# A change to a kernel

A Trainium2 kernel in raw Bass. Each change is traced through the code before it is run; then its result is given, and at the end why.

## The inputs

From the reference program:

~~~python
kernel_name = 'mk_gps_d2_gnn_r8_21a7ee'
~~~

The reference program's inputs, by name, type and shape:

~~~text
x: float32 [1250, 512]
src: int32 [20000]
dst: int32 [20000]
edge_attr_8: float32 [20000, 8]
L0_gnn_ln_g: float32 [512]
L0_gnn_ln_b: float32 [512]
L0_gnn_Wq: float32 [512, 512]
L0_gnn_bq: float32 [512]
L0_gnn_Wk: float32 [512, 512]
L0_gnn_bk: float32 [512]
L0_gnn_Wv: float32 [512, 512]
L0_gnn_bv: float32 [512]
L0_gnn_W1: float32 [512, 512]
L0_gnn_b1: float32 [512]
L0_gnn_W2: float32 [512, 512]
L0_gnn_b2: float32 [512]
L0_mix_Wqkv: float32 [1536, 512]
L0_mix_Wout: float32 [512, 512]
L0_mix_bout: float32 [512]
L0_ffn_Wg: float32 [512, 8]
L0_ffn_bg: float32 [8]
L0_ffn_W1: float32 [8, 512, 256]
L0_ffn_b1: float32 [8, 256]
L0_ffn_W2: float32 [8, 256, 512]
L0_ffn_b2: float32 [8, 512]
L1_gnn_W1l: float32 [512, 512]
L1_gnn_b1l: float32 [512]
L1_gnn_W1r: float32 [512, 512]
L1_gnn_W2l: float32 [512, 512]
L1_gnn_b2l: float32 [512]
L1_gnn_W2r: float32 [512, 512]
L1_gnn_ln1_w: float32 [512]
L1_gnn_ln1_b: float32 [512]
L1_gnn_ln2_w: float32 [512]
L1_gnn_ln2_b: float32 [512]
L1_mix_Wq: float32 [512, 512]
L1_mix_Wk: float32 [512, 512]
L1_mix_Wv: float32 [512, 512]
L1_mix_Wo: float32 [512, 512]
L1_mix_bo: float32 [512]
L1_mix_proj: float32 [266, 64]
L1_ffn_Wg: float32 [512, 16]
L1_ffn_bg: float32 [16]
L1_ffn_We: float32 [16, 512, 512]
L1_ffn_be: float32 [16, 512]
~~~

## The kernel

This version passes the check below. Parts that the changes do not touch are left out, as marked.

~~~python
from collections import namedtuple
from contextlib import ExitStack
import concourse.bass as bass
from concourse import mybir
import numpy as np
P = 128
N = 1250
D = 512
E = 20000
H = 8
HD = D // H
NT = 10
NP = NT * P
LAST = N - (NT - 1) * P
# ... lines 15 to 23 left out
M = 266
# ... lines 25 to 27 left out
SCALE = float(HD) ** -0.5
# ... lines 29 to 39 left out
def constants():
# ... lines 41 to 54 left out
    c[:, 648:650] = (i[:, None] // HD) == np.arange(2)[None, :]
    c[:, 656:784] = (i[:, None] // HD) == (i[None, :] // HD)
# ... lines 57 to 59 left out
class Build:
# ... lines 61 to 63 left out
    def over(self, name, new, shape, dt=F32, words=0):
        return self.nc.alloc_sbuf_tensor_at(f"s{self.stage}_{new}", shape, dt, offset=self.where[name] + 4 * words)
# ... lines 66 to 80 left out
    def semaphore(self, name):
        self.held.append(self.nc.alloc_semaphore(name))
# ... lines 83 to 90 left out
class Filler:
    def __init__(self, pe, banks, full, free):
        self.pe, self.banks, self.full, self.free, self.n = pe, banks, full, free, 0
    def take(self):
        n, k = self.n, len(self.banks)
        self.n += 1
        if n >= k:
            self.pe.wait_ge(self.free, n - k + 1)
        return self.banks[n % k]
    def done(self, ins):
        ins.then_inc(self.full, 1)
class Emptier:
    def __init__(self, eng, banks, full, free):
        self.eng, self.banks, self.full, self.free, self.n = eng, banks, full, free, 0
    def take(self):
        self.n += 1
        self.eng.wait_ge(self.full, self.n)
        return self.banks[(self.n - 1) % len(self.banks)]
    def done(self, ins):
        ins.then_inc(self.free, 1)
    def all_done(self):
        self.eng.wait_ge(self.free, self.n)
def product(nc, dst, lhs, rhs, first=True, last=True):
    for i, (x, y) in enumerate(zip(lhs, rhs)):
# ... lines 115 to 123 left out
    dst = fill.take()
    for t in range(nt):
        last = nc.tensor.transpose(dst[:, t * P:(t + 1) * P], rows[:, t0 + t, c * P:(c + 1) * P], ident)
    fill.done(last)
class Norm:
# ... lines 129 to 149 left out
    def apply(self, out, rows, t):
        return self.nc.scalar.activation(out[:, t, :], rows[:, t, :], ACT.Identity, scale=self.ln[:, 1, t:t + 1],
                                         bias=self.ln[:, 2, t:t + 1])
class RowNorm:
# ... lines 154 to 170 left out
    def apply(self, act, out, rows, n):
        act.wait_ge(self.ready_sem, n + 1)
        return self.nc.scalar.activation(out, rows, ACT.Identity, scale=self.ln[:, n % 4, 2:3], bias=self.ln[:, n % 4, 3:4])
# ... lines 174 to 177 left out
def prepare(b, top):
# ... lines 179 to 183 left out
    b.cols = psb("cols", [P, 28])
# ... lines 185 to 200 left out
    with ExitStack() as ctx:
# ... lines 202 to 211 left out
        pad = b.over("xn_rows", "pad", [P, ST // 4, RW])
# ... lines 213 to 217 left out
        lnb = b.over("hist", "lnb", [P, KC, P])
# ... lines 219 to 221 left out
        bias = sb("bias", [P, 2, D])
# ... lines 223 to 226 left out
        before = sb("before", [EP, EP], BF16)
        picks = [sb(f"pick{i}", [EP, 3, WB]) for i in range(2)]
        hilo = b.over("pick0", "hilo", [EP, 2, ET], I32)
# ... lines 230 to 233 left out
        bank = [ps(f"bank{i}", [P, D]) for i in range(8)]
# ... lines 235 to 246 left out
        def _(sp):
# ... lines 248 to 253 left out
            sp.dma_start(b.cols[:, :], a["c_cols"]).then_inc(s.gb_in, 16)
# ... lines 255 to 260 left out
            sp.dma_start(bias[:, 0, :], bcast(a[PROJ[0][1]])).then_inc(w_in[0], 16)
# ... lines 262 to 264 left out
            sp.dma_start(bias[:, 1, :], bcast(a[PROJ[1][1]])).then_inc(w_in[1], 16)
            for i in range(3):
                for j in range(NT):
                    n = i * NT + j
                    sp.wait_ge(s.kv_sb, n + 1)
                    if n == NT - 1:
                        sp.dma_start(w[0][:, :, :], row_chunks(a[PROJ[2][0]])).then_inc(w_in[2], 16)
                        sp.dma_start(bias[:, 0, :], bcast(a[PROJ[2][1]])).then_inc(w_in[2], 16)
# ... lines 273 to 295 left out
        def _(act):
            n = [0]
            def take():
                n[0] += 1
                act.wait_ge(s.tp, n[0])
                return bank[(n[0] - 1) % 4]
# ... lines 302 to 316 left out
            for t in range(NT):
                nc.scalar.activation(xn[:, t, :], b.R0[:, t, :], ACT.Identity, scale=ln[:, 1, t:t + 1],
                                     bias=ln[:, 2, t:t + 1]).then_inc(s.xn, 1)
            act.wait_ge(s.gb_in, 16)
            for t0, nt in GRP:
                for c in range(KC):
                    src = take()
                    cols = slice(t0 * P, (t0 + nt) * P)
                    nc.scalar.activation(xgT[:, c, cols], src[:, 0:nt * P], ACT.Copy, scale=b.cols[:, c:c + 1])
                    nc.scalar.activation(b.xnT[:, c, cols], src[:, 0:nt * P], ACT.Copy).then_inc(s.tp_free, 1)
        @block.vector
        def _(dve):
# ... lines 329 to 336 left out
            for part in range(4):
                t = slice(part * QT, (part + 1) * QT)
# ... lines 339 to 404 left out
            def project(i, t):
# ... lines 406 to 408 left out
                if t < 0:
                    dve.wait_ge(w_in[i], 32)
                    v.tensor_tensor(bias[:, i % 2, :], src[:, :], bias[:, i % 2, :], ALU.add).then_inc(s.mm_free, 1)
# ... lines 412 to 416 left out
                v.scalar_tensor_tensor(out=kvs[:, j % 4, :], in0=src[:, :], scalar=ln[:, 4, t:t + 1],
                                       in1=bias[:, i % 2, :], op0=ALU.mult, op1=ALU.add).then_inc(s.kv_sb, 1)
# ... lines 419 to 427 left out
            v.tensor_copy(lnb[:, :, :], b.cols[:, KC:2 * KC].unsqueeze(2).broadcast_to([P, KC, P])).then_inc(s.lnb, 1)
# ... lines 429 to 440 left out
            def take():
                n[0] += 1
                if n[0] > 4:
                    pe.wait_ge(s.tp_free, n[0] - 4)
                return bank[(n[0] - 1) % 4]
# ... lines 446 to 504 left out
def linear_attention(b, top):
    nc, a, cst = b.nc, b.a, b.cst
    ident = cst[:, 0:128]
    with ExitStack() as ctx:
        sb, ps, s = b.tools(ctx, "fa fa_free fd fd_free kmax kexp qsub qexp qn v_in krow qT_in ctx_in cv ca "
# ... lines 510 to 523 left out
        oh_hi = b.over("krow", "dst_hi", [P, ET * HB], BF16)
        oh_lo = b.over("krow", "dst_lo", [P, ET, LB], BF16, ET * HB // 2)
# ... lines 526 to 531 left out
        bank = [ps(f"bank{i}", [P, D]) for i in range(8)]
# ... lines 533 to 553 left out
        def _(pe):
# ... lines 555 to 614 left out
            for m in range(KC):
                pe.wait_ge(s.ctx_in, m + 1)
# ... lines 617 to 622 left out
        def _(act):
# ... lines 624 to 635 left out
            for m in range(KC):
                act.wait_ge(s.kmax, m + 1)
                nc.scalar.activation(kT[:, m, 0:N], kT[:, m, 0:N], ACT.Exp, bias=nmax[:, m:m + 1],
                                     accum_out=ksum[:, m:m + 1]).then_inc(s.kexp, 1)
            for t in range(NT):
                act.wait_ge(s.qsub, t + 1)
                nc.scalar.activation(q[:, t, :], q[:, t, :], ACT.Exp).then_inc(s.qexp, 1)
# ... lines 643 to 660 left out
        def _(dve):
# ... lines 662 to 674 left out
            each = lambda x: x.unsqueeze(2).broadcast_to([P, H, HD])
# ... lines 676 to 694 left out
            for m in range(KC):
                dve.wait_ge(s.fd, NT + m + 1)
                nc.vector.scalar_tensor_tensor(out=cx[:, m, :], in0=bank[4 + (NT + m) % 4][:, 0:P], scalar=rsum[:, m:m + 1],
                                               in1=cst[:, 656:784], op0=ALU.mult, op1=ALU.mult).then_inc(s.ctx_in, 1)
# ... lines 699 to 816 left out
def edge_softmax(b, top):
    nc, cst = b.nc, b.cst
    G = ST // 16
    with ExitStack() as ctx:
# ... lines 821 to 826 left out
        T = sb("T", [P, G, P])
# ... lines 828 to 835 left out
        bank = [ps(f"sb{i}", [P, D]) for i in range(8)]
# ... lines 837 to 917 left out
        def _(act):
# ... lines 919 to 924 left out
            nc.scalar.activation(W[:, :, :], W[:, :, :], ACT.Exp).then_inc(s.tpw, 1)
            act.wait_ge(s.tpw, 1)
def edge_sums(b, top):
    nc = b.nc
    with ExitStack() as ctx:
# ... lines 930 to 932 left out
        made, used, oh_s = (s.made0, s.made1), (s.used0, s.used1), (s.oh0, s.oh1)
# ... lines 934 to 962 left out
        def _(dve):
            link = chain(dve, s.cv)
            nc.vector.memset(zeros[:, :], 0.0).then_inc(s.zeroed, 1)
            def split(k):
                part = slice(k * PART, (k + 1) * PART)
# ... lines 968 to 973 left out
            for t in range(ST):
# ... lines 975 to 977 left out
                if u:
                    dve.wait_ge(used[i], u)
# ... lines 980 to 983 left out
                nc.vector.tensor_tensor(vw[i][:, :].rearrange("p (h d) -> p h d", h=H),
                                        vbuf[t % VB][:, :].rearrange("p (h d) -> p h d", h=H),
                                        W[:, t, :].unsqueeze(2).broadcast_to([P, H, HD]), ALU.mult).then_inc(made[i], 1)
        @block.tensor
        def _(pe):
            pe.wait_ge(s.zeroed, 1)
            at = bounds(b, pe)
            for j in range(NT):
# ... lines 992 to 997 left out
                with pe.Fori(at[j], at[j + 1]) as u:
                    for i in range(2):
# ... lines 1000 to 1007 left out
                        nc.tensor.matmul(V[:, :], ohf[i][:, :], vw[i][:, :], start=False, stop=False,
                                         skip_group_check=True).then_inc(used[i], 1)
# ... lines 1010 to 1028 left out
def attention_out(b, top):
    nc, a = b.nc, b.a
    ident = b.cst[:, 0:128]
    with ExitStack() as ctx:
# ... lines 1033 to 1035 left out
        bias = sb("bias", [P, 2, D])
        rden = sb("rden", [P, NT, H])
        norm = Norm(nc, sb, "x1")
        bank = [ps(f"bank{i}", [P, D]) for i in range(8)]
# ... lines 1040 to 1042 left out
        def _(sp):
# ... lines 1044 to 1046 left out
            sp.dma_start(bias[:, 0, :], bcast(a["L0_gnn_b2"])).then_inc(s.b_in, 16)
            sp.dma_start(bias[:, 1, :], bcast(a["L0_mix_bout"])).then_inc(s.b_in, 16)
        @block.gpsimd
        def _(pool):
            link = chain(pool, s.cp)
            pool.wait_ge(s.b_in, 32)
            link(nc.gpsimd.tensor_tensor(bias[:, 0, :], bias[:, 0, :], bias[:, 1, :], ALU.add))
            for t in range(NT):
                nc.gpsimd.tensor_tensor(R0[:, t, :], R0[:, t, :], bias[:, 0, :], ALU.add).then_inc(s.biased, 1)
        @block.vector
        def _(dve):
# ... lines 1058 to 1063 left out
            for t in range(NT):
                v.tensor_tensor(vals[:, t, :].rearrange("p (h d) -> p h d", h=H), vals[:, t, :].rearrange("p (h d) -> p h d", h=H),
                                rden[:, t, :].unsqueeze(2).broadcast_to([P, H, HD]), ALU.mult).then_inc(s.normed, 1)
            full = Emptier(dve, bank[4:], s.fd, s.fd_free)
# ... lines 1068 to 1075 left out
        def _(act):
            full = Emptier(act, bank[:4], s.fa, s.fa_free)
# ... lines 1078 to 1083 left out
            for m in range(KC):
                for c0, cw in CH:
                    src = full.take()
                    full.done(nc.scalar.activation(hT[:, m, c0:c0 + cw], src[:, 0:cw], ACT.Identity,
                                                   bias=b.cols[:, 8 + m:9 + m]))
# ... lines 1089 to 1100 left out
        def _(pe):
            fa = Filler(pe, bank[:4], s.fa, s.fa_free)
            fd = Filler(pe, bank[4:], s.fd, s.fd_free)
# ... lines 1104 to 1121 left out
def experts0(b, top):
    nc, a, cst = b.nc, b.a, b.cst
    ident = cst[:, 0:128]
    with ExitStack() as ctx:
# ... lines 1126 to 1142 left out
        bank = [ps(f"bank{i}", [P, D]) for i in range(8)]
        R0, xT = b.R0, b.xnT
        xh, xl = b.over("vals", "xh", [P, KC, NP], F32R), b.over("xnT", "xl", [P, KC, NP], F32R)
# ... lines 1146 to 1172 left out
        def _(pe):
            fa = Filler(pe, bank[:3], s.fa, s.fa_free)
            fd = Filler(pe, bank[3:], s.fd, s.fd_free)
# ... lines 1176 to 1191 left out
            for n, (e, i) in enumerate(ITEMS):
# ... lines 1193 to 1211 left out
        def _(act):
            full = Emptier(act, bank[:3], s.fa, s.fa_free)
# ... lines 1214 to 1216 left out
            nc.scalar.activation(pr[:, :, :], lg[:, :, :], ACT.Exp).then_inc(s.exp_s, 1)
# ... lines 1218 to 1224 left out
            for k in range(2 * len(ITEMS)):
# ... lines 1226 to 1230 left out
                full.done(nc.scalar.activation(g[k % 3][:, 0:cw], src[:, 0:cw], ACT.Gelu_apprx_tanh,
                                               bias=b.cols[:, 12 + 2 * e + k % 2:13 + 2 * e + k % 2]))
# ... lines 1233 to 1236 left out
        def _(dve):
            v = nc.vector
            link = chain(dve, s.cv)
            full = Emptier(dve, bank[3:], s.fd, s.fd_free)
            each = lambda x: x.unsqueeze(2).broadcast_to([P, NT, EXP0])
            col = lambda x: x.broadcast_to([P, NT, EXP0])
            for i, (c0, cw) in enumerate(CH):
# ... lines 1244 to 1277 left out
            for n, (e, i) in enumerate(ITEMS):
# ... lines 1279 to 1295 left out
def sage(b, top):
    nc, a, cst = b.nc, b.a, b.cst
    ident = cst[:, 0:128]
    with ExitStack() as ctx:
# ... lines 1300 to 1308 left out
        bank = [ps(f"bank{i}", [P, D]) for i in range(8)]
        R0, xn, xnT, AT = b.R0, b.vals, b.xnT, b.AT
        A32 = b.over("AT", "A32", [P, NT, NP])
# ... lines 1312 to 1329 left out
        def _(pe):
            fa = Filler(pe, bank[:2], s.fa, s.fa_free)
            fy = Filler(pe, bank[2:5], s.fy, s.fy_free)
            fd = Filler(pe, bank[5:], s.fd, s.fd_free)
# ... lines 1334 to 1363 left out
        def _(act):
            fa = Emptier(act, bank[:2], s.fa, s.fa_free)
            fy = Emptier(act, bank[2:5], s.fy, s.fy_half)
# ... lines 1367 to 1400 left out
        def _(dve):
            v = nc.vector
            link = chain(dve, s.cv)
            fy = Emptier(dve, bank[2:5], s.fy_half, s.fy_free)
            fd = Emptier(dve, bank[5:], s.fd, s.fd_free)
# ... lines 1406 to 1410 left out
                if t == 0:
                    dve.wait_ge(s.b_in, 16 * (layer + 1))
                src = fd.take()
                fd.done(v.tensor_tensor((h, xn)[layer][:, t, :], src[:, :], vec[:, 0, :], ALU.add))
                dve.wait_ge(s.fd_free, fd.n)
                dve.sem_inc(s.z_in, 1)
            for t in range(NT + 3):
                if t < NT:
                    norm.stats(dve, link, R0[:, t, :], t)
                if 1 <= t <= NT:
                    norm.scales(dve, link, t - 1)
                if t >= 3:
                    y_low_and_z(0, t - 3)
            for layer, out in ((0, h), (1, xn)):
                if layer:
                    for t in range(NT):
                        y_low_and_z(1, t)
                dve.wait_ge(s.lnv_in, 32 * (layer + 1))
                for t in range(NT + 3):
                    if t < NT:
                        src = fd.take()
                        fd.done(v.scalar_tensor_tensor(out=out[:, t, :], in0=src[:, :], scalar=rdeg[:, t:t + 1], in1=out[:, t, :],
                                                       op0=ALU.mult, op1=ALU.add))
                        fd.all_done()
                        norm.stats(dve, link, out[:, t, :], NT * (layer + 1) + t)
                    if 1 <= t <= NT:
                        norm.scales(dve, link, NT * (layer + 1) + t - 1)
                    if 2 <= t <= NT + 1:
                        dve.wait_ge(s.hn, layer * NT + t - 1)
                        v.tensor_tensor(out[:, t - 2, :], out[:, t - 2, :], vec[:, 1, :], ALU.mult).then_inc(s.hw, 1)
                    if t >= 3 and layer == 0:
                        dve.wait_ge(s.hb, t - 2)
                        v.scalar_tensor_tensor(out=h[:, t - 3, :], in0=h[:, t - 3, :], scalar=0.0, in1=xn[:, t - 3, :],
                                               op0=ALU.max, op1=ALU.add).then_inc(s.h1, 1)
        @block.gpsimd
        def _(pool):
            for layer, out in ((0, h), (1, xn)):
                pool.wait_ge(s.lnv_in, 32 * (layer + 1))
                for t in range(NT + 1):
                    if t < NT:
                        pool.wait_ge(s.hw, layer * NT + t + 1)
                        nc.gpsimd.tensor_tensor(out[:, t, :], out[:, t, :], vec[:, 2, :], ALU.add).then_inc(s.hb, 1)
                    if t:
                        u = t - 1
                        pool.wait_ge((s.h1, s.hb)[layer], layer * NT + u + 1)
                        if layer:
                            pool.wait_ge(s.mid, u + 1)
                        nc.gpsimd.tensor_tensor(R0[:, u, :], R0[:, u, :], out[:, u, :], ALU.add).then_inc((s.mid, s.x3a)[layer], 1)
def performer(b, top):
    nc, a, cst = b.nc, b.a, b.cst
    ident = cst[:, 0:128]
    EPS = 1e-4
    NORM = float(HD) ** -0.25
    VW = HD + 1
    with ExitStack() as ctx:
        sb, ps, s = b.tools(ctx, "xh xl w_in whs wls p_in p_zero ph pl v_in ones_in bo biased cv "
                                "fs fs_half fs_free fk fk_free sqs sq_used dg_free kin qin "
                                "km km_free gm gx gx_free kbias ek ek_free ekh ekl ctx_in ct ct_half ct_free kb_ps kb_in "
                                "dq dq_free kmx qbias rden scaled tq tq_half tq_free used oq_half oq_free fo fo_free o_in scr")
        T = [P, KC, NP]
        kh, kl = b.over("AT", "kh", T, F32R), b.over("AT", "kl", T, F32R, KC * NP)
        wst = b.over("AT", "wst", [P, KC, D], F32, 2 * KC * NP)
        xh, xl = b.over("vals", "xh", T, F32R), b.over("xnT", "xl", T, F32R)
        VN = NT * H * VW
        sb("v_reg", [P, max(2 * VN, 4 * 3 * D + 2 * 36 * HD)])
        vh, vl = (b.over("v_reg", n, [P, NT, H, VW], F32R, o) for n, o in (("vh", 0), ("vl", VN)))
        qp = [[b.over("v_reg", f"qp{i}{j}", [P, 3, D], F32R, (2 * i + j) * 3 * D) for j in range(2)]
              for i in range(2)]
        cx = [b.over("v_reg", f"cx{j}", [P, 36, HD], F32R, 12 * D + j * 36 * HD) for j in range(2)]
        heads_of = lambda x, cw, i: x[:cw, 12 * i:12 * i + 12, :].rearrange("p (q b) d -> p q b d", b=3)[:, :, 0:3:2, :]
        placed = lambda x, cw, i, h: x[:cw, 12 * i + 3 * (h // 2) + h % 2:12 * i + 3 * (h // 2) + h % 2 + 2, :].rearrange("p b d -> p (b d)")
        for n in ("E0", "E1"):
            sb(n, [P, H * M])
        cT, ks = sb("cT", [P, H, M]), sb("ks", [P, H, M])
        ef, eh, el = ([b.over(r, f"{n}{i}", [P, 4, M], dt, i * 4 * M) for i in range(2)]
                      for r, n, dt in (("E0", "ef", F32), ("E1", "eh", F32R), ("E0", "el", F32R)))
        WH, WL = ([b.over(r, f"{n}{i}", [P, KC, D], F32R) for i, r in enumerate(rs)]
                  for n, rs in (("WH", ("E0", "cT", "E0", "E1")), ("WL", ("E1", "ks", "E1", "cT"))))
        pj = sb("pj", [P, 2, M])
        ph, pl = sb("ph", [P, 2, M], F32R), sb("pl", [P, 2, M], F32R)
        sb("sq_reg", [P, 4 * M])
        sq = [b.over("sq_reg", f"sq{i}", [P, D], F32, i * D) for i in range(2)]
        eq = ef + [b.over("sq_reg", "ef2", [P, 4, M])]
        diag = sb("diag", [P, 2, NT, H])
        kmax, kb, qmax, qb, den, rd = (sb(n, [P, NT, H]) for n in ("kmax", "kb", "qmax", "qb", "den", "rd"))
        g1 = sb("g1", [P, 4])
        gr = sb("gr", [1, 4])
        ones = sb("ones", [P, P])
        scratch = sb("scratch", [P, M])
        bo = b.over("AT", "bo", [P, D], F32, 2 * KC * NP + KC * D)
        bank = [ps(f"bank{i}", [P, D]) for i in range(8)]
        R0 = b.R0
        valid = lambda t: P if t < NT - 1 else LAST
        GH = [(t0, nt, h) for t0, nt in GRP for h in range(H)]
        block = ctx.enter_context(nc.Block())
        @block.sync
        def _(sp):
            W = ("L1_mix_Wv", "L1_mix_Wk", "L1_mix_Wq", "L1_mix_Wo")
            sp.wait_ge(s.p_zero, 1)
            for i in range(2):
                sp.dma_start(pj[i * HD:(i + 1) * HD, i, :], a["L1_mix_projT"]).then_inc(s.p_in, 16)
            for i in range(4):
                if i:
                    sp.wait_ge(s.wls, i)
                sp.dma_start(wst[:, :, :], row_chunks(a[W[i]])).then_inc(s.w_in, 16)
                if i == 0:
                    sp.dma_start(bo[:, :], bcast(a["L1_mix_bo"])).then_inc(s.bo, 16)
        @block.gpsimd
        def _(pool):
            g = nc.gpsimd
            g.memset(pj[:, :, :], 0.0).then_inc(s.p_zero, 1)
            def split(i):
                pool.wait_ge(s.w_in, 16 * (i + 1))
                g.tensor_copy(WH[i][:, :, :], wst[:, :, :]).then_inc(s.whs, 1)
                pool.wait_ge(s.whs, i + 1)
                g.tensor_tensor(WL[i][:, :, :], wst[:, :, :], WH[i][:, :, :], ALU.subtract).then_inc(s.wls, 1)
            split(0)
            split(1)
            pool.wait_ge(s.p_in, 32)
            g.tensor_copy(ph[:, :, :], pj[:, :, :]).then_inc(s.ph, 1)
            pool.wait_ge(s.ph, 1)
            g.tensor_tensor(pl[:, :, :], pj[:, :, :], ph[:, :, :], ALU.subtract).then_inc(s.pl, 1)
            pool.wait_ge(s.bo, 16)
            for t in range(NT):
                g.tensor_tensor(R0[:, t, :], R0[:, t, :], bo[:, :], ALU.add).then_inc(s.biased, 1)
            pool.wait_ge(s.used, 2 * NT)
            split(2)
            for k, (t0, nt, h) in enumerate(GH):
                for t in range(nt):
                    if t == 0:
                        pool.wait_ge(s.rden, k + 1)
                    g.tensor_scalar(eq[k % 3][:, t, :], eq[k % 3][:, t, :], EPS, rd[:, t0 + t, h:h + 1], ALU.add,
                                    ALU.mult).then_inc(s.scaled, 1)
                if k == 2:
                    split(3)
# ... lines 1546 to 1551 stand in the diff
            dg = Filler(pe, bank[7:8], s.sq_used, s.dg_free)
            def transposed(i, x, nsq):
                pe.wait_ge(s.wls, i + 1)
                dst2 = dg.take()
                def squares(k):
                    m, (c0, cw) = k // len(CH), CH[k % len(CH)]
                    pe.wait_ge(s.sqs, nsq + k + 1)
                    for t in range(cw // P):
                        last = nc.tensor.matmul(dst2[:, (c0 // P + t) * H + 2 * m:(c0 // P + t) * H + 2 * m + 2],
                                                sq[k % 2][:, t * P:(t + 1) * P], cst[:, 648:650], start=True, stop=True)
                    last.then_inc(s.sq_used, 1)
                    return last
                for k in range(KC * len(CH)):
                    m, (c0, cw) = k // len(CH), CH[k % len(CH)]
                    dst = fs.take()
                    fs.done(product3(nc, dst[:, 0:cw], chunks(WH[i], m * P, P), chunks(WL[i], m * P, P),
                                     chunks(xh, c0, cw), chunks(xl, c0, cw)))
                    if k:
                        squares(k - 1)
                squares(KC * len(CH) - 1)
            pe.wait_ge(s.wls, 1)
            pe.wait_ge(s.xl, len(CH))
            for t in range(NT):
                dst = fs.take()
                fs.done(product3(nc, dst[:, :], tile(xh, t), tile(xl, t), chunks(WH[0]), chunks(WL[0])))
            transposed(1, None, 0)
# ... lines 1578 to 1588 stand in the diff
            pe.wait_ge(s.gm, 1)
            dst = gx.take()
            gx.done(nc.tensor.transpose(dst[0:1, 0:P], g1[:, 0:1], ident))
            pe.wait_ge(s.gm, 2)
            dst = gx.take()
            gx.done(nc.tensor.matmul(dst[:, 0:1], ones[0:1, :], gr[:, 0:1], start=True, stop=True))
            pe.wait_ge(s.km_free, km.n)
# ... lines 1596 to 1610 stand in the diff
                                last = nc.tensor.matmul(bank[4 + h][:VW, 0:M], x[:valid(u), u, 4 * r + h, :], y[:valid(u), h, :],
                                                        start=(u == 0 and i == 0), stop=(u == NT - 1 and i == 2),
                                                        skip_group_check=True)
                        last.then_inc(s.used, 1)
            pe.wait_ge(s.ctx_in, 8)
            pe.wait_ge(s.ek_free, ek.n)
            ct = Filler(pe, bank[0:3], s.ct, s.ct_free)
            for c0, cw in MC:
                dst = ct.take()
                for h in range(H):
                    last = nc.tensor.transpose(dst[:cw, h * HD:(h + 1) * HD], cT[:HD, h, c0:c0 + cw], ident[:HD, :HD])
                ct.done(last)
            kbf = Filler(pe, bank[4:7], s.kb_ps, s.kb_in)
            for h in range(H):
                dst = kbf.take()
                kbf.done(nc.tensor.matmul(dst[:, 0:M], ones[HD:VW, :], cT[HD:VW, h, :], start=True, stop=True))
            pe.wait_ge(s.ct_free, 3)
            dg.n = 0
            transposed(2, None, KC * len(CH))
            pe.wait_ge(s.qin, 1)
            pe.wait_ge(s.fs_free, fs.n)
            pe.wait_ge(s.kb_in, H)
            pe.wait_ge(s.dg_free, 2)
            dq = Filler(pe, bank[0:3], s.dq, s.dq_free)
            tq = Filler(pe, bank[3:6], s.tq, s.tq_free)
            oq = Filler(pe, bank[6:8], s.used, s.oq_free)
            nq = 0
            def dashes(k, tiles):
                if k < len(GH):
                    t0, nt, h = GH[k]
                    for t in tiles[:max(0, nt - tiles[0])]:
                        dst = dq.take()
                        dq.done(dash3(nc, dst[:, 0:M], t0 + t, h))
            for k in range(len(GH) + 3):
                dashes(k, (0, 1, 2))
                if k >= 3:
                    t0, nt, h = GH[k - 3]
                    pe.wait_ge(s.tq_free, 3 * (k - 2))
                    if h % 2 == 0:
                        pair = oq.take()
                    xs = qp[(k - 3) % 2]
                    ops = [(c, x, i, cw) for c, x in ((cx[0], xs[0]), (cx[1], xs[0]), (cx[0], xs[1])) for i, (_, cw) in enumerate(MC)]
                    for n, (c, x, i, cw) in enumerate(ops):
                        last = nc.tensor.matmul(pair[:, 0:nt * P], placed(c, cw, i, h), x[:cw, i, 0:nt * P], start=(h % 2 == 0 and n == 0),
                                                stop=(h % 2 == 1 and n == len(ops) - 1))
                    last.then_inc(s.used, 1)
                dashes(k, (3,))
                if 2 <= k < len(GH) + 2:
                    t0, nt, h = GH[k - 2]
                    nq += nt
                    pe.wait_ge(s.scaled, nq)
                    for c0, cw in MC:
                        dst = tq.take()
                        for t in range(nt):
                            last = nc.tensor.transpose(dst[:cw, t * P:(t + 1) * P], eq[(k - 2) % 3][:, t, c0:c0 + cw], ident)
                        tq.done(last)
            pe.wait_ge(s.oq_free, oq.n)
            pe.wait_ge(s.wls, 4)
            fo = Filler(pe, bank[0:6], s.fo, s.fo_free)
            for t in range(NT):
                dst = fo.take()
                fo.done(product3(nc, dst[:, :], tile(xh, t), tile(xl, t), chunks(WH[3]), chunks(WL[3])))
        @block.scalar
        def _(act):
            f = nc.scalar.activation
            for c0, cw in CH:
                f(xh[:, :, c0:c0 + cw], b.xnT[:, :, c0:c0 + cw], ACT.Copy).then_inc(s.xh, 1)
            fs = Emptier(act, bank[0:4], s.fs, s.fs_half)
            for t in range(NT):
                src = fs.take()
                fs.done(f(vh[:, t, :, 0:HD], src[:, :].rearrange("p (h d) -> p h d", h=H), ACT.Copy))
            def transposed(nsq):
                for k in range(KC * len(CH)):
                    m, (c0, cw) = k // len(CH), CH[k % len(CH)]
                    src = fs.take()
                    if nsq + k >= 2:
                        act.wait_ge(s.sq_used, nsq + k - 1)
                    f(sq[k % 2][:, 0:cw], src[:, 0:cw], ACT.Square, scale=NORM).then_inc(s.sqs, 1)
                    fs.done(f(kh[:, m, c0:c0 + cw], src[:, 0:cw], ACT.Copy, scale=NORM))
            transposed(0)
            act.wait_ge(s.kbias, 1)
            ek = Emptier(act, bank[0:4], s.ek, s.ek_free)
            for r in range(2):
# ... lines 1694 to 1700 stand in the diff
                act.wait_ge(s.used, (r + 1) * NT)
                for h in range(4):
                    f(cT[:VW, 4 * r + h, :], bank[4 + h][:VW, 0:M], ACT.Copy).then_inc(s.ctx_in, 1)
            ct = Emptier(act, bank[0:3], s.ct, s.ct_half)
            for i, (_, cw) in enumerate(MC):
                src = ct.take()
                ct.done(f(heads_of(cx[0], cw, i), src[:cw, :].rearrange("p (q b d) -> p q b d", q=4, b=2), ACT.Copy))
            kbe = Emptier(act, bank[4:7], s.kb_ps, s.kb_in)
            for h in range(H):
                src = kbe.take()
                kbe.done(f(ks[:, h, :], src[:, 0:M], ACT.Copy))
            transposed(KC * len(CH))
            dq = Emptier(act, bank[0:3], s.dq, s.dq_free)
            tq = Emptier(act, bank[3:6], s.tq, s.tq_half)
            for k in range(len(GH) + 3):
                if k < len(GH):
                    t0, nt, h = GH[k]
                    if k >= 3:
                        act.wait_ge(s.tq, 3 * (k - 2))
                    for t in range(nt):
                        act.wait_ge(s.qbias, dq.n + 1)
                        src = dq.take()
                        dq.done(f(eq[k % 3][:, t, :], src[:, 0:M], ACT.Exp, bias=qb[:, t0 + t, h:h + 1]))
                if k >= 3:
                    t0, nt, h = GH[k - 3]
                    if h % 2:
                        act.wait_ge(s.used, 2 * NT + k - 2)
                        f(xh[:, h // 2, t0 * P:(t0 + nt) * P], bank[6 + ((k - 3) // 2) % 2][:, 0:nt * P], ACT.Copy).then_inc(s.oq_half, 1)
                if 2 <= k < len(GH) + 2:
                    t0, nt, h = GH[k - 2]
                    if k >= 4:
                        act.wait_ge(s.used, 2 * NT + k - 3)
                    for i, (_, cw) in enumerate(MC):
                        src = tq.take()
                        tq.done(f(qp[(k - 2) % 2][0][:cw, i, 0:nt * P], src[:cw, 0:nt * P], ACT.Copy))
        @block.vector
        def _(dve):
            v = nc.vector
            link = chain(dve, s.cv)
            v.memset(ones[:, :], 1.0)
            link(v.memset(kmax[:, :, :], -BIG))
            one = ones[:, 0:NT * H].rearrange("p (t h w) -> p t h w", t=NT, h=H)
            link(v.tensor_copy(vh[:, :, :, HD:VW], one))
            link(v.tensor_scalar(vl[:, :, :, HD:VW], one, 0.0, None, ALU.mult))
            dve.sem_inc(s.ones_in, 1)
            for i, (c0, cw) in enumerate(CH):
                dve.wait_ge(s.xh, i + 1)
                v.tensor_tensor(xl[:, :, c0:c0 + cw], b.xnT[:, :, c0:c0 + cw], xh[:, :, c0:c0 + cw], ALU.subtract).then_inc(s.xl, 1)
            fs = Emptier(dve, bank[0:4], s.fs_half, s.fs_free)
            for t in range(NT):
                src = fs.take()
                fs.done(v.tensor_tensor(vl[:, t, :, 0:HD], src[:, :].rearrange("p (h d) -> p h d", h=H), vh[:, t, :, 0:HD], ALU.subtract))
            def transposed(i, done):
                for k in range(KC * len(CH)):
                    m, (c0, cw) = k // len(CH), CH[k % len(CH)]
                    src = fs.take()
                    fs.done(v.scalar_tensor_tensor(out=kl[:, m, c0:c0 + cw], in0=src[:, 0:cw], scalar=NORM,
                                                   in1=kh[:, m, c0:c0 + cw], op0=ALU.mult, op1=ALU.subtract))
                dve.wait_ge(s.fs_free, fs.n)
                dve.sem_inc(done, 1)
                dve.wait_ge(s.sq_used, i * KC * len(CH))
                v.tensor_scalar(diag[:, i - 1, :, :], bank[7][:, 0:NT * H].rearrange("p (t h) -> p t h", t=NT), 0.5, None,
# ... lines 1763 to 1769 stand in the diff
                    km.done(v.tensor_reduce(kmax[:valid(t), t, h:h + 1], src[:valid(t), 0:M], AX.X, ALU.max))
            km.all_done()
            v.tensor_reduce(g1[:, 0:1], kmax[:, :, :], AX.XY, ALU.max).then_inc(s.gm, 1)
            gx = Emptier(dve, bank[7:8], s.gx, s.gx_free)
            src = gx.take()
            gx.done(v.tensor_reduce(gr[:, 0:1], src[0:1, 0:P], AX.X, ALU.max))
            gx.all_done()
            dve.sem_inc(s.gm, 1)
            src = gx.take()
            gx.done(v.tensor_copy(g1[:, 1:2], src[:, 0:1]))
            gx.all_done()
            v.tensor_scalar(kb[:, :, :], diag[:, 0, :, :], -1.0, g1[:, 1:2], ALU.mult, ALU.subtract).then_inc(s.kbias, 1)
# ... lines 1782 to 1787 stand in the diff
                                       in1=eh[n % 2][:w, :, :], op0=ALU.add, op1=ALU.subtract).then_inc(s.ekl, 1)
            ct = Emptier(dve, bank[0:3], s.ct_half, s.ct_free)
            for i, (_, cw) in enumerate(MC):
                src = ct.take()
                ct.done(v.tensor_tensor(heads_of(cx[1], cw, i), src[:cw, :].rearrange("p (q b d) -> p q b d", q=4, b=2),
                                        heads_of(cx[0], cw, i), ALU.subtract))
            for x in cx:
                link(v.tensor_scalar(x[:, 1:36:3, :], ones[:, 0:HD].unsqueeze(1).broadcast_to([P, 12, HD]), 0.0, None, ALU.mult))
            transposed(2, s.qin)
            dve.wait_ge(s.kb_in, H)
            tq = Emptier(dve, bank[3:6], s.tq_half, s.tq_free)
            oq = Emptier(dve, bank[6:8], s.oq_half, s.oq_free)
            n, before = 0, 0
            for k in range(len(GH) + 3):
                if 1 <= k <= len(GH):
                    t0, nt, h = GH[k - 1]
                    before += nt
                    dve.wait_ge(s.dq_free, before)
                    for t in range(nt):
                        if before - nt + t:
                            dve.wait_ge(s.scr, before - nt + t)
                        v.scalar_tensor_tensor(out=scratch[:, :], in0=eq[(k - 1) % 3][:, t, :], scalar=EPS, in1=ks[:, h, :],
                                               op0=ALU.add, op1=ALU.mult, accum_out=den[:, t0 + t, h:h + 1]).then_inc(s.scr, 1)
                    dve.wait_ge(s.scr, before)
                    v.reciprocal(rd[:, t0:t0 + nt, h:h + 1], den[:, t0:t0 + nt, h:h + 1]).then_inc(s.rden, 1)
                if k < len(GH):
                    t0, nt, h = GH[k]
                    for t in range(t0, t0 + nt):
                        n += 1
                        dve.wait_ge(s.dq, n)
                        v.tensor_reduce(qmax[:, t, h:h + 1], bank[(n - 1) % 3][:, 0:M], AX.X, ALU.max, negate=True).then_inc(s.kmx, 1)
                        dve.wait_ge(s.kmx, n)
                        v.tensor_tensor(qb[:, t, h:h + 1], qmax[:, t, h:h + 1], diag[:, 1, t, h:h + 1], ALU.subtract).then_inc(s.qbias, 1)
                if k >= 3:
                    t0, nt, h = GH[k - 3]
                    if h % 2:
                        src = oq.take()
                        cols = slice(t0 * P, (t0 + nt) * P)
                        oq.done(v.tensor_tensor(xl[:, h // 2, cols], src[:, 0:nt * P], xh[:, h // 2, cols], ALU.subtract))
                if 2 <= k < len(GH) + 2:
                    t0, nt, h = GH[k - 2]
                    for i, (_, cw) in enumerate(MC):
                        src = tq.take()
                        tq.done(v.tensor_tensor(qp[(k - 2) % 2][1][:cw, i, 0:nt * P], src[:cw, 0:nt * P],
                                                qp[(k - 2) % 2][0][:cw, i, 0:nt * P], ALU.subtract))
            fo = Emptier(dve, bank[0:6], s.fo, s.fo_free)
            for t in range(NT):
                dve.wait_ge(s.biased, t + 1)
                src = fo.take()
                fo.done(v.tensor_tensor(R0[:, t, :], R0[:, t, :], src[:, :], ALU.add))
            fo.all_done()
def expert1(b, top):
    nc, a, cst = b.nc, b.a, b.cst
    ident = cst[:, 0:128]
    with ExitStack() as ctx:
        sb, ps, s = b.tools(ctx, "fa fa_free fd fd_free g_in stats sd scaled xf xfT_in mean sc ex idx we_in be_in gate "
                                "y cv out_s")
        wg, bg = sb("wg", [P, KC, EXP1]), sb("bg", [1, EXP1])
        we, be = sb("we", [P, KC, D]), sb("be", [P, D])
        mean = sb("mean", [P, KC])
        sc = sb("sc", [1, 4, EXP1])
        mx8, ix8 = sb("mx8", [1, 8]), sb("ix8", [1, 8], U32)
        gate = sb("gate", [P, 1])
        ones = sb("ones", [1, P])
        y = sb("y", [P, NT, D])
        norm = Norm(nc, sb, "n")
        bank = [ps(f"bank{i}", [P, D]) for i in range(8)]
        R0, xfT, xf = b.R0, b.xnT, b.vals
        block = ctx.enter_context(nc.Block())
        @block.sync
        def _(sp):
            sp.dma_start(wg[:, :, :], row_chunks(a["L1_ffn_Wg"])).then_inc(s.g_in, 16)
            sp.dma_start(bg[:, :], bcast(a["L1_ffn_bg"], 1)).then_inc(s.g_in, 16)
            sp.wait_ge(s.idx, 1)
            e = sp.value_load(ix8[0:1, 0:1], min_val=0, max_val=EXP1 - 1)
            w = a["L1_ffn_We"].rearrange("e (c p) n -> p e c n", p=P)
            for c in range(KC):
                sp.dma_start(we[:, c, :], w[:, bass.ds(e, 1), c, :]).then_inc(s.we_in, 16)
            sp.dma_start(be[:, :], a["L1_ffn_be"][bass.ds(e, 1), :].broadcast_to([P, D])).then_inc(s.be_in, 16)
            for t in range(NT):
                sp.wait_ge(s.y, t + 1)
                rows = P if t < NT - 1 else LAST
                sp.dma_start(b.out[t * P:t * P + rows, :], y[:rows, t, :]).then_inc(s.out_s, 16)
            sp.wait_ge(s.out_s, 16 * NT)
        @block.tensor
        def _(pe):
            fa = Filler(pe, bank[:4], s.fa, s.fa_free)
            fd = Filler(pe, bank[4:], s.fd, s.fd_free)
# ... lines 1876 to 1891 left out
        def _(act):
            full = Emptier(act, bank[:4], s.fa, s.fa_free)
# ... lines 1894 to 1904 left out
            nc.scalar.activation(sc[:, 1, :], sc[:, 0, :], ACT.Exp).then_inc(s.ex, 1)
        @block.vector
        def _(dve):
            v = nc.vector
            link = chain(dve, s.cv)
            full = Emptier(dve, bank[4:], s.fd, s.fd_free)
# ... lines 1911 to 1970 left out
~~~

## The check

Each version is built for the chip and then run in the instruction-level simulator with its race detector on. The run must end, and the outputs must be finite and agree with the reference within bounds. A version can fail by a data race, a semaphore race, a deadlock, NaN or inf, wrong values, a read of memory that it has not written, or a refusal by the build. The simulator fills memory that was never written with NaN and refuses most reads of bytes that still belong to an earlier tile.

## Change 1, to the kernel above

~~~diff
--- before.py
+++ after.py
@@ -1546,6 +1546,13 @@
         def dash3(nc, dst, t, h):
             c, cols = h // 2, slice(t * P, (t + 1) * P)
             return product3(nc, dst, [kh[:, c, cols]], [kl[:, c, cols]], [ph[:, h % 2, :]], [pl[:, h % 2, :]])
+        def dash_pair(nc, dsts, t, h):
+            c, cols = h // 2, slice(t * P, (t + 1) * P)
+            for n, (x, y) in enumerate(((kh, ph), (kl, ph), (kh, pl))):
+                for i, dst in enumerate(dsts):
+                    half = slice(i * HD, (i + 1) * HD)
+                    last = nc.tensor.matmul(dst[:, 0:M], x[half, c, cols], y[half, i, :], start=(n == 0), stop=(n == 2))
+            return last
         @block.tensor
         def _(pe):
             fs = Filler(pe, bank[0:4], s.fs, s.fs_free)
@@ -1578,11 +1585,11 @@
             pe.wait_ge(s.pl, 1)
             pe.wait_ge(s.kin, 1)
             pe.wait_ge(s.fs_free, fs.n)
-            km = Filler(pe, bank[0:4], s.km, s.km_free)
-            for t in range(NT):
-                for h in range(H):
-                    dst = km.take()
-                    km.done(dash3(nc, dst[:, 0:M], t, h))
+            km = Filler(pe, bank[0:6], s.km, s.km_free)
+            for t in range(NT):
+                for h in range(0, H, 2):
+                    dsts = [km.take(), km.take()]
+                    dash_pair(nc, dsts, t, h).then_inc(s.km, 2)
             pe.wait_ge(s.ones_in, 1)
             gx = Filler(pe, bank[7:8], s.gx, s.gx_free)
             pe.wait_ge(s.dg_free, 1)
@@ -1596,15 +1603,15 @@
             pe.wait_ge(s.gx_free, 2)
             ek = Filler(pe, bank[0:4], s.ek, s.ek_free)
             for r in range(2):
-                if r:
-                    pe.wait_ge(s.ctx_in, 4)
-                for t in range(NT + 1):
+                for t in range(NT + 2):
                     if t < NT:
-                        for h in range(4):
-                            dst = ek.take()
-                            ek.done(dash3(nc, dst[:, 0:M], t, 4 * r + h))
-                    if t:
-                        u, n = t - 1, r * NT + t - 1
+                        for h in range(0, 4, 2):
+                            dsts = [ek.take(), ek.take()]
+                            dash_pair(nc, dsts, t, 4 * r + h).then_inc(s.ek, 2)
+                    if r and t == 2:
+                        pe.wait_ge(s.ctx_in, 4)
+                    if t >= 2:
+                        u, n = t - 2, r * NT + t - 2
                         pe.wait_ge(s.ekl, n + 1)
                         for h in range(4):
                             for i, (x, y) in enumerate(((vh, eh[n % 2]), (vl, eh[n % 2]), (vh, el[n % 2]))):
@@ -1694,7 +1701,7 @@
                 for t in range(NT):
                     n = r * NT + t
                     if n >= 2:
-                        act.wait_ge(s.used, n - 1)
+                        act.wait_ge(s.ekl, n - 1)
                     for h in range(4):
                         src = ek.take()
                         ek.done(f(ef[n % 2][:valid(t), h, :], src[:valid(t), 0:M], ACT.Exp, bias=kb[:valid(t), t, 4 * r + h:4 * r + h + 1]))
@@ -1763,7 +1770,7 @@
                                 ALU.mult).then_inc(s.dg_free, 1)
                 dve.wait_ge(s.dg_free, i)
             transposed(1, s.kin)
-            km = Emptier(dve, bank[0:4], s.km, s.km_free)
+            km = Emptier(dve, bank[0:6], s.km, s.km_free)
             for t in range(NT):
                 for h in range(H):
                     src = km.take()
@@ -1782,6 +1789,8 @@
             for n in range(2 * NT):
                 w = valid(n % NT)
                 dve.wait_ge(s.ek_free, 4 * n + 4)
+                if n >= 2:
+                    dve.wait_ge(s.used, n - 1)
                 v.tensor_scalar_add(eh[n % 2][:w, :, :], ef[n % 2][:w, :, :], EPS).then_inc(s.ekh, 1)
                 dve.wait_ge(s.ekh, n + 1)
                 v.scalar_tensor_tensor(out=el[n % 2][:w, :, :], in0=ef[n % 2][:w, :, :], scalar=EPS,
~~~

### Trace

1. The diff, in order.
 - `dash_pair` is added. It issues three matmuls per head over `kh`/`kl` and `ph`/`pl`, on the 64-partition halves 0:64 and 64:128, interleaved over two destination banks.
 - The `km` Filler goes from `bank[0:4]` to `bank[0:6]`, takes two banks at a time, and does one `then_inc(s.km, 2)`.
 - The PE `ek` loop runs to `NT + 2`. It issues pairs with `then_inc(s.ek, 2)`, the `ctx_in` wait moves to t == 2, and the context matmuls lag by two tiles.
 - On ACT, `act.wait_ge(s.used, n - 1)` becomes `act.wait_ge(s.ekl, n - 1)`, in front of writes to `ef[n % 2]`.
 - The DVE `km` Emptier goes to `bank[0:6]`.
 - The DVE gains `dve.wait_ge(s.used, n - 1)` for n >= 2, in front of writes to `eh[n % 2]`.

2. `dash_pair`, values. For h = 2, c = 1 and i = 0 reads `kh[0:64, 1, cols]` with `ph[0:64, 0, :]`; i = 1 reads `kh[64:128, 1, cols]` with `ph[64:128, 1, :]`. The sync block loads `pj[i * HD:(i + 1) * HD, i, :]`, so those are exactly the nonzero halves. `dash3` contracted 128 rows with zeros in the other half, and the sum is the same. The products hi·hi, lo·hi and hi·lo are all present. Each destination has start at n = 0 and stop at n = 2. K = 64 with row starts 0 and 64 is legal, and the output is 266 fp32 = 1064 bytes, inside one 2 KiB bank.

3. Could the two row tiles collide in PSUM? The Trainium skill's PSUM page forbids different row tiles in one bank at once. In `km`, take numbers 0,1 give banks 0,1; 4,5 give 4,5; 6,7 give 0,1. With six or four banks, an even take is always half 0 on an even bank and an odd take half 1 on an odd bank. The two halves never share a bank, and reuse waits on `free`. Closed.

4. Is one increment for two banks sound? The last matmul issued is the third of dst 1. The skill's TensorE page says matmuls complete in program order and that a single increment on the last tile is sound. The consumer at take 1 waits for 1 and meets 2; at take 2 it meets 2. In the final `km` pair, takes 78 and 79 leave `s.km` at 80, and the DVE waits up to 80. An increment of 2 on a matmul departs from the customary 1 for compute; no printed line shows a refusal of it.

5. Are banks 4 and 5 free for `km`? Before this point `fs` uses banks 0 to 3 and `dg` uses bank 7. Afterwards context matmuls write `bank[4 + h]`, behind `pe.wait_ge(s.km_free, km.n)` with km.n = 80. The first context matmul has start=True. The DVE Emptier has the same six banks, so the indices agree. No fault.

6. The `ek` counts on PE, r = 0.
 - t = 0: takes 0..3 have no wait, and `s.ek` reaches 4.
 - t = 1: takes 4..7 wait for `ek_free` 1..4, given by ACT at n = 0, which has no other wait.
 - t = 2: takes 8..11 wait for `ek_free` 5..8, given by ACT at n = 1. `s.ek` then reaches 12, and the contexts for u = 0 wait for `ekl` >= 1.
 - DVE n = 0 waits for `ek_free` 4 and gives `ekl` 1.
 - DVE n = 2 waits for `ek_free` 12 and `used` 1, given by PE at t = 2.
 - A middle trip, t = 5: takes 20..23 wait for `ek_free` 17..20, which ACT n = 4 gives once `ekl` is 3 (DVE n = 2, after `used` 1). This resolves.
 - t = 10, 11: contexts 8 and 9 only, so `used` reaches 10.

 ACT then waits for `used` >= 10, copies the contexts and gives `ctx_in` 4. For r = 1, PE may issue t = 0 and 1 before that wait, but only into banks 0 to 3. At t = 2 it waits for `ctx_in` 4 before rewriting banks 4 to 7. The last trip is n = 19 and `used` reaches 20. There is no cycle.

7. `eh` protection. DVE at n writes `eh[n % 2]`, last read by PE's context n - 2. That context increments `used` to n - 1, and the added DVE wait asks for n - 1. At n = 2 it asks for 1, at n = 19 for 18. Closed for `eh`, and also for the DVE's own write of `el`.

8. Does the ACT write of `ef[n % 2]` still have all its earlier readers behind it? By name, `ef` is read by the DVE in the `eh` and `el` instructions, and `ekl` >= n - 1 follows both. But the storage lines say `("E0", "ef", F32), ("E1", "eh", F32R), ("E0", "el", F32R)`, each with offset `i * 4 * M`. So `ef0` and `el0` both occupy words 0 to 1063 of `E0`, and `ef1` and `el1` both occupy words 1064 to 2127. `el` is computed in place over `ef`. A write to `ef[n % 2]` is therefore a write over `el[n % 2]`, whose reader is PE in the pair `(vh, el[n % 2])`.

9. Run n = 2 on that storage. DVE n = 0 writes `el[0]` and `ekl` becomes 1. PE at t = 2 issues its dash pairs, `s.ek` rises to 10 after the first pair, then PE issues the u = 0 contexts, which read `el[0]`. ACT at n = 2 waits for `ekl` >= 1, met, and in `ek.take()` for `s.ek` >= 9, met by the first dash pair of that same trip. It then writes the Exp into `ef[0]`. Both waits are satisfied before the u = 0 contexts have been issued, let alone finished.

10. Could another line order them? ACT's earlier waits at n = 0 and 1 are only on `s.ek`. The DVE's `used` wait at n = 2 comes after `ek_free` >= 12, so it follows ACT's write instead of holding it back. `used` told ACT that PE had read `el`, and the ACT wait on it is now gone inside the loop. Nothing behind the `ekl` >= 1 that ACT waits for at n = 2 depends on PE's context for u = 0. The same gap repeats at n = 3 and onward; at n = 10 the `used` >= 10 wait between the rounds covers it for n = 10 and 11, and it reopens from n = 12.

11. Weighing. The bank widening, half-array products, counts and the `ctx_in` move hold up. The ACT write over `el0`, unordered with PE's context reads, exists on every schedule, since no semaphore path joins the two. The race detector should meet it at the third tile of round 0. Wrong values may follow as well, but the unordered access is expected to be reported first.

Verdict before the run: it fails with a data race (chance of passing: 3 in 100).

### Result

The version failed with a data race.

~~~text
RaceCondition: Single-core race (core 0)
WRITE(s13_ef0_13501) without proper synchronization with prior op READ(s13_el0_13505) which is PE instruction #5145, but this WRITE is only synchronized with PE instructions through #5136.
Prior Instruction I-14384 :  PE Matmult out=[dt.float32@s13_bank4_set:[[512, 65], [1, 266]]] in=[dt.float32r@s13_el0_13505_set:[[1064, 128], [1, 266]], dt.float32r@s13_vh_13493_set:[[5200, 128], [1, 65]]] start_tensor_calc=False stop_tensor_calc=False tile_size=(128, 128) tile_position=(0, 0) 
Current Instruction I-16283 : ACT Activation wait:S[ek_13]>=9 out=[dt.float32@s13_ef0_13501_set:[[1064, 128], [1, 266]]] in=[dt.float32@s13_bank0_set:[[512, 128], [1, 266]], dt.float32@s13_kb_set+16:[[80, 128], [1, 1]], 1, 0] func=ActivationFunctionType.Exp  update:S[ek_free_13]++1
~~~

## Trying a fix

Steps 8 and 9 found it: ACT's `ef0` write, released by `ek_13` >= 9, is ordered only through PE #5136, while PE #5145 reads `el0` in the same `E0` words. Moving `el` to `ks` keeps ACT's `ekl` wait.

~~~diff
--- before.py
+++ after.py
@@ -1484,5 +1484,5 @@
         cT, ks = sb("cT", [P, H, M]), sb("ks", [P, H, M])
         ef, eh, el = ([b.over(r, f"{n}{i}", [P, 4, M], dt, i * 4 * M) for i in range(2)]
-                      for r, n, dt in (("E0", "ef", F32), ("E1", "eh", F32R), ("E0", "el", F32R)))
+                      for r, n, dt in (("E0", "ef", F32), ("E1", "eh", F32R), ("ks", "el", F32R)))
         WH, WL = ([b.over(r, f"{n}{i}", [P, KC, D], F32R) for i, r in enumerate(rs)]
                   for n, rs in (("WH", ("E0", "cT", "E0", "E1")), ("WL", ("E1", "ks", "E1", "cT"))))
~~~

With `el` in `ks`, `ekl` covers every reader of `ef`, and the DVE's `used` wait covers PE's reads of `eh` and `el`. Two slots need 2128 words, exactly `H * M`. `WL[1]` in `ks` is finished before this loop, and ACT refills `ks` only after `used` reaches 20. The main remaining risk is the half-array products, whose values the first run never reached. Chance of passing: 88 in 100.

The patched version passed the check.

The pass confirms that `el` can live in `ks` and that the outputs computed with the half-array products agree with the reference within bounds; the patched version was not run on a chip. The patch cures the fault and gives up no part of the change. The forecast's "whose values the first run never reached" is wrong: the `km` products come before the race in PE's program, and only their comparison was not reached.

## Why change 1 failed

When two names share storage, a write through one must be ordered after every earlier read of those bytes through either. The storage line gave `ef` and `el` one region and one offset. Before the change `act.wait_ge(s.used, n - 1)` protected them, since `used` counts PE's finished context reads; `ekl` shows only that the DVE has read `ef` and written `el`.

A chip would be exposed too: the bytes are shared, and the Trainium skill's overview calls unsynchronised concurrent access to the same memory a real hazard. Whether data is actually corrupted on a chip was not tried.

The trace in hindsight. The trace's forecast was right. Step 8 decided it by looking up the storage of both names; steps 9 and 10 then gave the wait and the unordered read that the message reported. Step 4's open point, an increment of 2 on a matmul, is settled as far as the build and simulator go, since the patched version keeps it. The same pass supports the counts of step 6 in the simulator only; the bank split of step 3 rests on the take numbers in the code. No second fault showed.

To carry over. When a change replaces a wait on a buffer's last reader by a wait on an intermediate stage, look up the storage of both names. If the stage's output is laid over its input, the first writer must still be ordered after the output's last reader, or the output needs other storage that is free until that reader is done.
